# A change to a kernel

A Trainium2 kernel in raw Bass. Each change is traced through the code before it is run; then its result is given, and at the end why.

## The inputs

From the reference program:

~~~python
kernel_name = 'mk_xattn_ffn_d2_seqx_r4_7c2863'
~~~

The reference program's inputs, by name, type and shape:

~~~text
x: float32 [8, 256, 256]
ctx_768: float32 [8, 256, 192]
mask_BxS2_bf1: bool [8, 256]
L0_xattn_Wq: float32 [256, 256]
L0_xattn_Wk: float32 [192, 256]
L0_xattn_Wv: float32 [192, 256]
L0_xattn_Wo: float32 [256, 256]
L0_ffn_norm_gamma: float32 [256]
L0_ffn_slot_norm_gamma: float32 [256]
L0_ffn_slot_embeds: float32 [8, 128, 256]
L0_ffn_w1: float32 [8, 256, 1024]
L0_ffn_b1: float32 [8, 1024]
L0_ffn_w2: float32 [8, 1024, 256]
L0_ffn_b2: float32 [8, 256]
L1_xattn_w_q: float32 [256, 1024]
L1_xattn_w_k: float32 [192, 1024]
L1_xattn_w_v: float32 [192, 1024]
L1_xattn_w_out: float32 [1024, 256]
L1_xattn_b_out: float32 [256]
L1_ffn_W_r: float32 [256, 256]
L1_ffn_W_k: float32 [256, 256]
L1_ffn_W_v: float32 [256, 256]
L1_ffn_mu_r: float32 [256]
L1_ffn_mu_k: float32 [256]
~~~

## The kernel

This version passes the check below. Parts that the changes do not touch are left out, as marked.

~~~python
from contextlib import ExitStack
import concourse.bass as bass
from concourse import mybir
F32 = mybir.dt.float32
F32R = mybir.dt.float32r
U8 = mybir.dt.uint8
I32 = mybir.dt.int32
ALU = mybir.AluOpType
ACT = mybir.ActivationFunctionType
AX = mybir.AxisListType
P = 128
MASKED = 2.0 ** 100
# ... lines 13 to 18 left out
def terms(a_hi, a_lo, b_hi, b_lo):
    return ((a_hi, b_hi), (a_lo, b_hi), (a_hi, b_lo))
def halves(bank):
    return bank.rearrange("p (a n) -> p a n", a=2)
# ... lines 23 to 28 left out
        self.half = sb(f"{name}_half", [P, n], I32)
        self.root = sb(f"{name}_root", [P, 3, n], F32)
        self.step = sem(f"{name}_step")
class Buffers:
    def __init__(self, sb, sem, i, KC, N, D):
        NT, DT = N // P, D // P
# ... lines 35 to 70 left out
def xattn_ffn_kernel(nc, a, out):
    B, N, D = a["x"].shape
    C = a["ctxT"].shape[1]
    KC = C // 2
    H = 16
    HD0 = D // H
    A1 = a["w_q"].shape[1]
    HD1 = A1 // H
    E, S, _ = a["slots"].shape
    HID = a["w1"].shape[2]
    NT = N // P
    DT = D // P
# ... lines 83 to 89 left out
    HT = HID // P
    HP = H // 2
    BH = B // 2
    assert N == 256 and D == 256 and S == P and HD0 == 16 and HD1 == 64 and B == 8 and HT == 8
    x1_dram = nc.dram_tensor("x1_dram", (B, P, NT, D), F32, kind="Internal").ap()
    slots_dram = nc.dram_tensor("slots_dram", (E, P, DT, B, S), F32, kind="Internal").ap()
    comb_dram = nc.dram_tensor("comb_dram", (B, P, E, N), F32, kind="Internal").ap()
    eo_dram = nc.dram_tensor("eo_dram", (E, P, B, D), F32, kind="Internal").ap()
    with ExitStack() as ctx:
        place = ExitStack()
        def sb(name, shape, dt):
            return place.enter_context(nc.sbuf_tensor(name, shape, dt))
        def sem(name):
            return ctx.enter_context(nc.semaphore(name))
# ... lines 104 to 110 left out
        u1 = Buffers(sb, sem, "_1", KC, N, D)
        slot_norm = Norm(sb, sem, "slot_norm", E)
# ... lines 113 to 116 left out
        wk0 = sb("wk0", [KC, 2, 2, 2 * D], F32R)
        wv0 = sb("wv0", [KC, 2, 2, D], F32R)
        wo0 = sb("wo0", [P, 2, G, D], F32R)
        snT = sb("snT", [P, 2, DT, M], F32R)
        rT_hi = sb("rT_hi", [P, DT, N], F32R)
        rT_lo = sb("rT_lo", [P, DT, N], F32R)
# ... lines 123 to 140 left out
        with ExitStack() as sub:
            raw0 = sub.enter_context(nc.sbuf_tensor("raw0", [P, 3584], F32))
            slot_raw = sub.enter_context(nc.sbuf_tensor("slot_raw", [P, E, D], F32))
        comb = sb("comb", [P, NT, M], F32)
        comb_stat = sb("comb_stat", [P, 3, NT], F32)
# ... lines 146 to 159 stand in the diff
        eo = sb("eo", [P, 2, 2, 2, D], F32)
        place.close()
# ... lines 162 to 174 stand in the diff
        x2 = sb("x2", [P, NT, D], F32)
        x2_bias = sb("x2_bias", [P, NT, D], F32)
        x2_res = sb("x2_res", [P, NT, D], F32)
        x3n = sb("x3n", [P, NT, D], F32)
        x3 = sb("x3", [P, NT, D], F32)
        b_out = sb("b_out_sb", [P, D], F32)
        mu = sb("mu_sb", [P, 2, 2, DT], F32)
        xs = sb("xs", [P, DT, N + 1], F32)
        gate = sb("gate", [P, NT, D], F32)
        scratch = sb("scratch", [P, 2, DT, N], F32)
        ka_hi = sb("ka_hi", [P, DT, N], F32R)
        ka_lo = sb("ka_lo", [P, DT, N], F32R)
        y_out = sb("y_out", [P, NT, D], F32)
        comb_s = sb("comb_s", [P, 2, E // 2, N], F32R)
        eo_s = sb("eo_s", [P, 2, E // 2, D], F32R)
        v1_hi = sb("v1_hi", [P, NT, A1], F32R)
        v1_lo = sb("v1_lo", [P, NT, A1], F32R)
        mixed = sb("mixed", [P, 2, DT, N], F32)
# ... lines 193 to 199 stand in the diff
        small_loaded = sem("small_loaded")
        consts_made = sem("consts_made")
        w0_hi = sem("w0_hi")
        w0_lo = sem("w0_lo")
# ... lines 204 to 222 left out
        sl_loaded = sem("sl_loaded")
        w1_loaded = sem("w1_loaded")
        w2_loaded = sem("w2_loaded")
        b_loaded = sem("b_loaded")
        e_hi = sem("e_hi")
        e_lo_dve = sem("e_lo_dve")
        e_lo_pool = sem("e_lo_pool")
        h_ready = sem("h_ready")
        gelu_done = sem("gelu_done")
        h_hi_made = sem("h_hi_made")
# ... lines 233 to 239 stand in the diff
        tables_loaded = sem("tables_loaded")
        tables_made = sem("tables_made")
        comb_loaded = sem("comb_loaded")
        eo_loaded = sem("eo_loaded")
# ... lines 244 to 261 left out
        block = ctx.enter_context(nc.Block())
        NU1 = H + PAIRS
        SPLIT_STEPS = (0, 1, 3, 4)
        HU = 2 * HT
        NSPLIT = 10
        def at(b, per, k):
            return b * per + max(k, 0)
        def end_part(engine, i):
            engine.drain().then_inc(part_done[i], 1)
            engine.wait_ge(part_done[i], 5)
# ... lines 272 to 277 left out
        def since(v):
            return max(v, 0) if isinstance(v, int) else v
        def pe_unit_transposes(pe, w, u, m):
            pe.wait_ge(w.norm_ready, since(u + 1))
            pe.wait_ge(w.prob_lo_ready, since(u - 1))
# ... lines 283 to 300 left out
        def act_unit_exp(act, w, u, m):
# ... lines 302 to 304 left out
            for q in range(2):
                last = nc.scalar.activation(w.ex[:, m, q, :], halves(ps_s[:, m % 2, :])[:, q, :], ACT.Exp,
                                            bias=w.neg_max[:, m, q:q + 1], accum_out=w.row_sum[:, m, q:q + 1])
# ... lines 308 to 322 left out
        def dve_lo(dst, full, hi):
            return nc.vector.tensor_tensor(dst, full, hi.bitcast(F32), ALU.subtract)
# ... lines 325 to 381 left out
        def base_of(uses, b):
# ... lines 383 to 385 left out
            for i in range(3):
                before, own, after = count(i, 1), count(i, 0), count(i, -1)
# ... lines 388 to 401 left out
        RAW = {"wq0": slice(0, 1024), "wk0": slice(1024, 2048), "wv0": slice(2048, 2560), "wo0": slice(2560, 3584)}
# ... lines 403 to 420 left out
        def part1_pe(pe):
# ... lines 422 to 436 left out
            def use_g(b, has, n):
# ... lines 438 to 450 left out
                elif kind in ("q", "k"):
                    if kind == "k":
                        pe.wait_ge(w.ctx_lo_made, b + off + 1)
                    wt, src_hi, src_lo = (wq0, w.xT_hi, w.xT_lo) if kind == "q" else (wk0, w.ctxT_hi, w.ctxT_lo)
                    for i2 in range(2):
                        cols = slice((2 * int(k) + i2) * P, (2 * int(k) + i2 + 1) * P)
                        prods = [p for c in range(2) for p in terms(wt[:, 0, c, cols], wt[:, 1, c, cols],
# ... lines 458 to 460 left out
                elif kind == "v":
                    cols = slice(int(k) * P, int(k) * P + P)
                    for t in range(NT):
                        tt = slice(t * P, t * P + P)
                        prods = [p for c in range(2) for p in terms(w.ctxT_hi[:, c, tt], w.ctxT_lo[:, c, tt],
# ... lines 466 to 468 left out
                elif kind == "logit":
                    t, half = int(k) % 2, int(k) // 2
                    tt, m = slice(t * P, t * P + P), slice(half * 512, half * 512 + 512)
                    prods = [p for c in range(DT) for p in terms(rT_hi[:, c, tt], rT_lo[:, c, tt],
# ... lines 473 to 500 left out
            def product(b, has, n):
# ... lines 502 to 524 left out
                else:
# ... lines 526 to 534 left out
                    for d in range(DT):
                        dd = slice(d * P, d * P + P)
                        prods = [p for t in range(NT) for p in terms(xr_hi[:, t, dd], xr_lo[:, t, dd],
# ... lines 538 to 560 left out
        def part1_act(act):
# ... lines 562 to 567 left out
            def copy_g(b, has, n):
# ... lines 569 to 594 left out
                elif kind == "logit":
                    t, half = int(k) % 2, int(k) // 2
# ... lines 597 to 660 left out
        def part1_dve(dve):
# ... lines 662 to 684 left out
            for i, (name, wt, kp, scale, loaded) in enumerate((("wq0", wq0, P, HD0 ** -0.5, wq0_loaded),
# ... lines 686 to 688 left out
                full = raw0[0:kp, RAW[name]]
                hi = wt[:, 0, :, :].rearrange("p c n -> p (c n)")
                lo = wt[:, 1, :, :].rearrange("p c n -> p (c n)")
# ... lines 692 to 831 left out
        def part1_sp(sp):
# ... lines 833 to 843 left out
            def move_half(b, batch, has, j):
# ... lines 845 to 849 left out
                for i in range(GH):
                    rows, hh = slice(RH * i, RH * i + RH), slice(2 * GH * j + i, 2 * GH * (j + 1), GH)
                    for dst, at_row, src in ((q_rows, 0, q_mix), (q_rows, RH, q_mix), (k_rows, 0, k_hi), (k_rows, RH, k_lo)):
                        sp.dma_start(dst[at_row:at_row + RH, hh, :].bitcast(F32), src[rows, gg, :].bitcast(F32)).then_inc(qk_moved[j], 16)
                sp.dma_start(k_rows[2 * RH:2 * RH + 1, 2 * GH * j:2 * GH * (j + 1), :].bitcast(F32),
                             mask_bias[0:1, batch, :].bitcast(F32).unsqueeze(1).to_broadcast([1, 2 * GH, N])).then_inc(qk_moved[j], 16)
            sp.wait_ge(mask_made, 1)
            def turn(b, has):
                if 1 in has:
                    sp.wait_ge(w.xn_made, b + 1)
                    sp.sem_inc(sp_passed, 1)
                    sp.dma_start(w.x_in[:, :, :], a["x"][b + 1, :, :].rearrange("(t p) d -> p t d", p=P)).then_inc(w.x_loaded, 16)
                    sp.wait_ge(w.ctx_lo_made, b + 1)
                    sp.sem_inc(sp_passed, 1)
# ... lines 864 to 867 left out
                if -1 in has:
                    sp.wait_ge(w.sum_taken, b)
                    sp.sem_inc(sp_passed, 1)
                    sp.dma_start(x1_dram[b - 1, :, :, :], x1[:, :, :]).then_inc(x1_stored, 16)
                if 0 in has:
                    sp.wait_ge(w.sum_taken, b)
                    sp.sem_inc(sp_passed, 1)
# ... lines 875 to 879 left out
        def split_pieces():
            def w1_piece(i):
                cols = slice(i * 2 * P, (i + 1) * 2 * P)
                return w1_raw[:, :, cols], w1_s[:, 0, :, cols], w1_s[:, 1, :, cols]
            def w2_piece(i):
                rows = slice(2 * i, 2 * i + 2)
                return w2_raw[:, rows, :], w2_s[:, 0, rows, :], w2_s[:, 1, rows, :]
            def sl_piece(i):
                cols = slice(i * 512, i * 512 + 512)
                return sl_raw[:, :, cols], sl_s[:, 0, :, cols], sl_s[:, 1, :, cols]
            pieces = [(sl_loaded, sl_piece(0))]
            for i in range(4):
                pieces += [(w1_loaded, w1_piece(i)), (w2_loaded, w2_piece(i))]
            return pieces + [(sl_loaded, sl_piece(1))]
# ... lines 894 to 1002 stand in the diff
               a["w_q"].rearrange("(c p) n -> p c n", c=2), HD1 ** -0.5),
              (wk1[:, :, :, :].rearrange("p s c n -> p s (c n)"), eo_flat, KC, 2,
               a["w_k"].rearrange("(c p) n -> p c n", c=2), 1.0),
              (wv1[:, :, :, :].rearrange("p s c n -> p s (c n)"), comb_flat, KC, 2,
               a["w_v"].rearrange("(c p) n -> p c n", c=2), 1.0),
              (wo1[:, :, :, :].rearrange("p s c n -> p s (c n)"), eo_flat, P, HP,
# ... lines 1009 to 1014 stand in the diff
            (11, 1): ("mix_k", -1, 1, 0), (12, 0): ("mix_r", -1, 0, 1), (12, 1): ("pair0", 1, 1, 1),
            (13, 1): ("v0", 1, 1, 1), (14, 0): ("mix_v", -1, 0, 1), (14, 1): ("pair1", 1, 1, 1),
            (15, 0): ("v1", 1, 1, 1)}
        def unit3(b, n):
            if isinstance(b, int) and ((b <= 0 and n < 0) or b < 0 or (b == B and n >= 0)):
                return None
            return b * H + n
        def pair_of(n):
            return ((n - 6) // 2, 0) if n >= 6 else ((n + H - 6) // 2, -1)
        def has_pair(b, off):
# ... lines 1025 to 1031 stand in the diff
                if use is None:
                    return
                name, off, _, by_act, by_dve = use
                pe.wait_ge(w.g_hi, by_act)
                pe.wait_ge(w.g_lo, by_dve)
                nb = b + off
                if name[:7] == "experts":
                    half = int(name[7])
                    pe.wait_ge(cs_lo, nb * PAIRS + 2 * half + 2)
                    pe.wait_ge(es_lo, nb * PAIRS + 2 * half + 2)
                    for t in range(NT):
                        tt = slice(t * P, t * P + P)
                        for e in range(E // 2):
                            for k, (l, r) in enumerate(terms(comb_s[:, 0, e, tt], comb_s[:, 1, e, tt],
                                                             eo_s[:, 0, e, :], eo_s[:, 1, e, :])):
                                last = nc.tensor.matmul(halves(ps_g)[:, t, :], l, r, start=e == 0 and k == 0,
                                                        stop=e == E // 2 - 1 and k == 2)
                elif name[0] == "v":
                    t, half = int(name[1]) % 2, int(name[1]) // 2
                    pe.wait_ge(w.ctx_lo_made, nb + 1)
                    tt, m = slice(t * P, t * P + P), slice(half * 512, half * 512 + 512)
                    prods = [p for c in range(2) for p in terms(w.ctxT_hi[:, c, tt], w.ctxT_lo[:, c, tt],
                                                                wv1[:, 0, c, m], wv1[:, 1, c, m])]
                    for k, (l, r) in enumerate(prods):
                        last = nc.tensor.matmul(ps_g, l, r, start=k == 0, stop=k == 5)
                elif name[:4] == "pair":
                    p = int(name[4])
                    pe.wait_ge(w.ctx_lo_made, nb + 1)
                    cols = slice(p * P, p * P + P)
                    for i, (wt, hi, lo) in enumerate(((wq1, w.xT_hi, w.xT_lo), (wk1, w.ctxT_hi, w.ctxT_lo))):
                        prods = [x for c in range(2) for x in terms(wt[:, 0, c, cols], wt[:, 1, c, cols],
# ... lines 1063 to 1071 left out
                elif name == "mix_k":
                    pe.wait_ge(mix_lo_made, nb + 1)
                    for m in range(DT):
                        mm = slice(m * P, m * P + P)
                        prods = [x for c in range(DT) for x in terms(wf[:, 0, 1, c, mm], wf[:, 1, 1, c, mm],
# ... lines 1077 to 1079 left out
                else:
                    if name == "mix_v":
                        pe.wait_ge(ka_lo_made, nb + 1)
                    i, hi, lo = (0, mix_hi[:, 0], mix_lo[:, 0]) if name == "mix_r" else (2, ka_hi, ka_lo)
                    for t in range(NT):
                        tt = slice(t * P, t * P + P)
                        prods = [x for c in range(DT) for x in terms(hi[:, c, tt], lo[:, c, tt],
# ... lines 1087 to 1090 left out
            def scores(b, has, n):
# ... lines 1092 to 1097 left out
                pe.wait_ge(w.exp_ready, since(unit3(b, n) - 1))
# ... lines 1099 to 1105 left out
            def product(b, has, n):
# ... lines 1107 to 1109 left out
                if h % 2 == 0:
                    pe.wait_ge(w.oT_lo_ready, since(nb * HP + p - 1))
# ... lines 1112 to 1115 left out
                cols = slice(p * P, p * P + P)
                prods = [x for k in range(NT) for x in terms(v1_hi[:, k, cols], v1_lo[:, k, cols],
                                                             w.prob_hi[:, n % 2, k, :], w.prob_lo[:, n % 2, k, :])]
                for k, (l, r) in enumerate(prods):
                    last = nc.tensor.matmul(halves(ps_o[:, p % 2, :])[:, h % 2, :], l, r, start=k == 0, stop=k == 5)
                last.then_inc(w.pv_done, 1)
            def turn(b, has):
                for n in range(H):
# ... lines 1124 to 1128 left out
                    if n % 2 == 1:
                        p, off = pair_of(n - 1)
                        if has_pair(b, off):
                            pe_out_proj(pe, w, b + off, p, HP, wo1)
                    if unit3(b, n - 4) is not None:
                        product(b, has, n - 4)
                    use_g(b, has, (n, 1))
# ... lines 1136 to 1145 stand in the diff
                    return
                name, off, number, _, _ = use
                nb = b + off
                act.wait_ge(w.g_ready, number + 1)
                if name[0] == "v":
                    t, half = int(name[1]) % 2, int(name[1]) // 2
                    act.wait_ge(w.pv_done, since(nb * H - (H // 2 if half == 0 else 0)))
                    nc.scalar.activation(v1_hi[:, t, half * 512:half * 512 + 512], ps_g, ACT.Copy).then_inc(w.g_hi, 1)
                elif name[:4] == "pair":
                    p = int(name[4])
                    act.wait_ge(w.scores_ready, since(nb * H + 2 * p - 2))
                    nc.scalar.activation(qk_hi[:, p % 2, :, :], halves(ps_g), ACT.Copy).then_inc(w.g_hi, 1)
                elif name == "xT":
                    nc.scalar.activation(w.xT_hi[:, :, :], halves(ps_g), ACT.Copy).then_inc(w.g_hi, 1)
                elif name == "shift":
                    act.wait_ge(mix_made, nb)
                    nc.scalar.activation(xs[:, :, 1:N + 1], halves(ps_g), ACT.Copy).then_inc(w.g_hi, 1)
# ... lines 1163 to 1165 left out
            def turn(b, has):
                for n in range(H):
# ... lines 1168 to 1170 left out
                    if n % 2 == 0:
                        p, off = pair_of(n)
                        if has_pair(b, off):
                            act.wait_ge(w.pv_done, (b + off) * H + 2 * p + 2)
                            act.wait_ge(w.oproj_done, since((b + off) * HP + p - 1))
# ... lines 1176 to 1182 left out
                    if n in SPLIT_STEPS and 1 in has:
                        c = SPLIT_STEPS.index(n)
                        ee, to = slice(2 * c, 2 * c + 2), slice(2 * (c % 2), 2 * (c % 2) + 2)
# ... lines 1186 to 1190 left out
                        nc.scalar.activation(comb_s[:, 0, to, :], comb_raw[:, ee, :], ACT.Copy).then_inc(cs_hi, 1)
                        act.wait_ge(eo_loaded, b * 16 + 32)
                        nc.scalar.activation(eo_s[:, 0, to, :], eo_raw[:, ee, :], ACT.Copy).then_inc(cs_hi, 1)
                    if n == 9 and -1 in has:
                        act.wait_ge(mix_made, b)
                        act.wait_ge(w.g_ready, base_of(USES3, b)[0])
                        nc.scalar.activation(mix_hi[:, :, :, :], mixed[:, :, :, :], ACT.Copy).then_inc(mix_hi_made, 1)
                    if n == 11 and 1 in has:
# ... lines 1199 to 1201 left out
                        nc.scalar.activation(w.ctxT_hi[:, :, :], w.ctxT[:, :, :], ACT.Copy).then_inc(w.ctx_hi_made, 1)
                    if n == 13 and -1 in has:
                        act.wait_ge(ksq_done, b)
                        nc.scalar.activation(ka_hi[:, :, :], scratch[:, 1, :, :], ACT.Copy).then_inc(ka_hi_made, 1)
# ... lines 1206 to 1208 left out
                if -1 in has:
                    act.wait_ge(out_made, b)
                    act.dma_start(out[b - 1, :, :].rearrange("(t p) d -> p t d", p=P), y_out[:, :, :]).then_inc(out_stored, 16)
            turns(act, turn)
# ... lines 1213 to 1223 stand in the diff
                nc.vector.tensor_scalar(mu[:, i, 1, :], mu[:, i, 0, :], -1.0, 1.0, ALU.mult, ALU.add).then_inc(tables_made, 1)
            def read_g(b, has, key):
                use = use_of(USES3, b, has, key)
                if use is None or not USES3[key][3]:
                    return
                name, off, number, by_act, _ = use
# ... lines 1230 to 1234 left out
                if name == "experts0":
                    dve.wait_ge(w.x_loaded, nb * 16 + 16)
                    dve.wait_ge(x2_made, nb)
                    nc.vector.tensor_tensor(x2_half[:, :, :], halves(ps_g), w.x_in[:, :, :], ALU.add).then_inc(w.g_lo, 1)
                elif name == "experts1":
                    dve.wait_ge(x2_biased, nb)
                    dve.wait_ge(w.g_lo, use_of(USES3, b, has, (1, 1))[4] + 1)
                    nc.vector.tensor_tensor(x2[:, :, :], halves(ps_g), x2_half[:, :, :], ALU.add).then_inc(w.g_lo, 1)
                elif name[0] == "v":
                    t, half = int(name[1]) % 2, int(name[1]) // 2
                    m = slice(half * 512, half * 512 + 512)
                    dve_lo(v1_lo[:, t, m], ps_g, v1_hi[:, t, m]).then_inc(w.g_lo, 1)
                elif name[:4] == "pair":
                    p = int(name[4])
                    dve_lo(qk_lo[:, p % 2, :, :], halves(ps_g), qk_hi[:, p % 2, :, :]).then_inc(w.g_lo, 1)
                elif name == "xT":
                    dve_lo(w.xT_lo[:, :, :], halves(ps_g), w.xT_hi[:, :, :]).then_inc(w.g_lo, 1)
                elif name == "mix_r":
                    dve.wait_ge(out_made, nb)
                    nc.vector.tensor_scalar(gate[:, :, :], halves(ps_g), -1.0, EXP_MAX, ALU.mult, ALU.min).then_inc(w.g_lo, 1)
                else:
                    dve.wait_ge(gate_step, nb * 2 + 2)
                    nc.vector.tensor_tensor(gate[:, :, :], halves(ps_g), gate[:, :, :], ALU.mult).then_inc(w.g_lo, 1)
            def turn(b, has):
                for n in range(H):
# ... lines 1260 to 1321 left out
                    if n == 12 and -1 in has:
                        dve.wait_ge(w.g_hi, use_of(USES3, b, has, (11, 1))[3] + 1)
                        nc.vector.tensor_tensor(scratch[:, 1, :, :], scratch[:, 0, :, :], scratch[:, 0, :, :],
                                                ALU.mult).then_inc(ksq_done, 1)
                    if n == 13 and -1 in has:
                        dve.wait_ge(gate_exp, b)
                        nc.vector.tensor_scalar(gate[:, :, :], gate[:, :, :], 1.0, None, ALU.add).then_inc(gate_step, 1)
# ... lines 1329 to 1331 left out
                    if n == 15 and -1 in has:
                        dve.wait_ge(w.g_lo, use_of(USES3, b, has, (14, 0))[4] + 1)
                        dve.wait_ge(out_stored, b * 16 - 16)
                        nc.vector.tensor_tensor(y_out[:, :, :], gate[:, :, :], x3[:, :, :], ALU.add).then_inc(out_made, 1)
            turns(dve, turn)
        def part3_pool(pool):
            w = u3
            pool.wait_ge(tables_loaded, 32)
            def turn(b, has):
                for n in range(H):
                    if unit3(b, n - 1) is not None:
                        pool_unit_norm(pool, w, unit3(b, n - 1), (n - 1) % 4)
                    if n in SPLIT_STEPS and 1 in has:
                        c = SPLIT_STEPS.index(n)
                        ee, to = slice(2 * c, 2 * c + 2), slice(2 * (c % 2), 2 * (c % 2) + 2)
                        pool.wait_ge(cs_hi, (b + 1) * 2 * PAIRS + 2 * c + 2)
                        nc.gpsimd.tensor_tensor(eo_s[:, 1, to, :], eo_raw[:, ee, :], eo_s[:, 0, to, :].bitcast(F32),
                                                ALU.subtract).then_inc(es_lo, 1)
                    if n == 1 and 0 in has:
                        pool.wait_ge(x2_made, b + 1)
                        pool.wait_ge(x2_moved, b)
                        nc.gpsimd.tensor_tensor(x2_bias[:, :, :], x2[:, :, :],
                                                b_out[:, :].unsqueeze(1).to_broadcast([P, NT, D]),
                                                ALU.add).then_inc(x2_biased, 1)
                    if n == 9 and -1 in has:
                        pool.wait_ge(mix_hi_made, b)
                        nc.gpsimd.tensor_tensor(mix_lo[:, :, :, :].rearrange("p i c n -> p (i c n)"),
                                                mixed[:, :, :, :].rearrange("p i c n -> p (i c n)"),
                                                mix_hi[:, :, :, :].rearrange("p i c n -> p (i c n)").bitcast(F32),
                                                ALU.subtract).then_inc(mix_lo_made, 1)
                    if n == 11 and 1 in has:
                        pool.wait_ge(w.ctx_hi_made, b + 2)
                        nc.gpsimd.tensor_tensor(w.ctxT_lo[:, :, :], w.ctxT[:, :, :], w.ctxT_hi[:, :, :].bitcast(F32),
                                                ALU.subtract).then_inc(w.ctx_lo_made, 1)
                    if n == 13 and -1 in has:
                        pool.wait_ge(ka_hi_made, b)
                        nc.gpsimd.tensor_tensor(ka_lo[:, :, :], scratch[:, 1, :, :], ka_hi[:, :, :].bitcast(F32),
                                                ALU.subtract).then_inc(ka_lo_made, 1)
# ... lines 1370 to 1383 stand in the diff
                    sp.sem_inc(sp_passed, 1)
                    sp.dma_start(w.x_in[:, :, :], x1_dram[b + 1, :, :, :]).then_inc(w.x_loaded, 16)
                    sp.wait_ge(cs_lo, (b + 1) * PAIRS)
                    sp.sem_inc(sp_passed, 1)
                    sp.dma_start(comb_raw[:, :, :], comb_dram[b + 1, :, :, :]).then_inc(comb_loaded, 16)
                    sp.wait_ge(es_lo, (b + 1) * PAIRS)
                    sp.sem_inc(sp_passed, 1)
                    sp.dma_start(eo_raw[:, :, :], eo_dram[:, :, b + 1, :].rearrange("e p d -> p e d")).then_inc(eo_loaded, 16)
                    sp.wait_ge(w.ctx_lo_made, b + 1)
                    sp.sem_inc(sp_passed, 1)
# ... lines 1394 to 1397 left out
        def _(pe):
            part1_pe(pe)
            end_part(pe, 0)
            part2_pe(pe)
# ... lines 1402 to 1404 left out
        def _(act):
            part1_act(act)
            end_part(act, 0)
            part2_act(act)
# ... lines 1409 to 1411 left out
        def _(dve):
# ... lines 1413 to 1418 left out
        def _(pool):
# ... lines 1420 to 1425 left out
        def _(sp):
# ... lines 1427 to 1431 left out
def kernel(**inputs):
# ... lines 1433 to 1444 left out
    b1 = i["L0_ffn_b1"]
# ... lines 1446 to 1479 left out
~~~

## The check

Each version is built for the chip and then run in the instruction-level simulator with its race detector on. The run must end, and the outputs must be finite and agree with the reference within bounds. A version can fail by a data race, a semaphore race, a deadlock, NaN or inf, wrong values, a read of memory that it has not written, or a refusal by the build. The simulator fills memory that was never written with NaN and refuses most reads of bytes that still belong to an earlier tile. The race detector takes semaphore waits and drains, with what follows from them, as order. Queue order serves between TensorE's matmuls and transposes, except in the row-tile case below; on another engine it does not order a compute instruction's write after an earlier compute instruction's read, whatever the distance. It also counts as data races, when nothing orders them, two engines on one PSUM bank and 32-partition quadrant, reads included; two matmuls from different row tiles of one tiling mode into one bank and quadrant; and two Pool instructions in which different Q7 cores both read or both write the same 16 partitions, the cores being counted from each operand's start partition. A wait on an engine's compute instruction covers its earlier compute instructions. Most reads of SBUF or PSUM bytes last written under another tensor's name are refused, padding included.

## Change 1, to the kernel above

~~~diff
--- before.py
+++ after.py
@@ -146,14 +146,23 @@
         combT = sb("combT", [P, E, N], F32)
         slot_out = sb("slot_out", [P, PAIRS, DT, N], F32)
         place.close()
+        def both(name, shape, dt):
+            return ctx.enter_context(nc.sbuf_tensor(name, shape, dt))
+        wq1 = both("wq1", [P, 2, DT, A1], F32R)
+        wk1 = both("wk1", [KC, 2, 2, A1], F32R)
+        wv1 = both("wv1", [KC, 2, 2, A1], F32R)
+        wo1 = both("wo1", [P, 2, HP, D], F32R)
+        wf = both("wf_sb", [P, 2, 3, DT, D], F32R)
+        comb_raw = both("comb_raw", [P, E, N], F32)
+        eo_raw = both("eo_raw", [P, E, D], F32)
         w1_raw = sb("w1_raw", [P, DT, HID], F32)
         w2_raw = sb("w2_raw", [P, HT, D], F32)
         sl_raw = sb("sl_raw", [P, DT, B * S], F32)
         w1_s = sb("w1_s", [P, 2, DT, HID], F32R)
         w2_s = sb("w2_s", [P, 2, HT, D], F32R)
         sl_s = sb("sl_s", [P, 2, DT, B * S], F32R)
-        b1_sb = sb("b1_sb", [P, HT], F32)
-        b2_sb = sb("b2_sb", [P, D], F32)
+        b1_sb = sb("b1_sb", [P, E, HT], F32)
+        b2_sb = sb("b2_sb", [P, E, D], F32)
         h_raw = sb("h_raw", [P, 2, 512], F32)
         h_hi = sb("h_hi", [P, 4, 512], F32R)
         h_lo = sb("h_lo", [P, 4, 512], F32R)
@@ -162,13 +171,6 @@
         u3 = Buffers(sb, sem, "_3", KC, N, D)
         x2_norm = Norm(sb, sem, "x2_norm", NT)
         x3_norm = Norm(sb, sem, "x3_norm", NT)
-        wq1 = sb("wq1", [P, 2, DT, A1], F32R)
-        wk1 = sb("wk1", [KC, 2, 2, A1], F32R)
-        wv1 = sb("wv1", [KC, 2, 2, A1], F32R)
-        wo1 = sb("wo1", [P, 2, HP, D], F32R)
-        wf = sb("wf_sb", [P, 2, 3, DT, D], F32R)
-        comb_raw = sb("comb_raw", [P, E, N], F32)
-        eo_raw = sb("eo_raw", [P, E, D], F32)
         qk_hi = sb("qk_hi", [P, 2, 2, N], F32R)
         qk_lo = sb("qk_lo", [P, 2, 2, N], F32R)
         x2_half = sb("x2_half", [P, NT, D], F32)
@@ -193,7 +195,7 @@
         mix_hi = sb("mix_hi", [P, 2, DT, N], F32R)
         mix_lo = sb("mix_lo", [P, 2, DT, N], F32R)
         place.close()
-        dve_passed, sp_passed = sem("dve_passed"), sem("sp_passed")
+        dve_passed, sp_passed, act_passed = sem("dve_passed"), sem("sp_passed"), sem("act_passed")
         part_done = [sem(f"part_done{i}") for i in range(2)]
         wq0_loaded, wk0_loaded, wv0_loaded, wo0_loaded = (sem(f"{n}0_loaded") for n in ("wq", "wk", "wv", "wo"))
         slots_loaded = sem("slots_loaded")
@@ -233,7 +235,7 @@
         h_lo_made = sem("h_lo_made")
         eo_part = sem("eo_part")
         eo_made = sem("eo_made")
-        eo_stored = sem("eo_stored")
+        eo_stored = [sem(f"eo_stored{i}") for i in range(2)]
         raw_loaded = [sem("raw_loaded0"), sem("raw_loaded1")]
         w3_hi = sem("w3_hi")
         w3_lo = sem("w3_lo")
@@ -894,109 +896,6 @@
         PIECES = split_pieces()
         h_banks = [ps_s[:, 0, :], ps_s[:, 1, :], ps_t[:, 0, :], ps_t[:, 1, :]]
         eo_banks = [ps_o, ps_yg]
-        def part2_pe(pe):
-            with pe.Fori(0, E) as e:
-                for n in range(HU + 2):
-                    if n < HU:
-                        half, hc = n // HT, n % HT
-                        if n == 0:
-                            pe.wait_ge(e_lo_dve, at(e, 2, 2))
-                        elif n < HT and n % 2 == 0:
-                            pe.wait_ge(e_lo_pool, at(e, 8, n))
-                        elif n == HT:
-                            pe.wait_ge(e_lo_pool, at(e, 8, 8))
-                        pe.wait_ge(gelu_done, at(e, HU, n - 3))
-                        cols, m = slice(hc * P, hc * P + P), slice(half * 512, half * 512 + 512)
-                        prods = [p for c in range(DT) for p in terms(w1_s[:, 0, c, cols], w1_s[:, 1, c, cols],
-                                                                     sl_s[:, 0, c, m], sl_s[:, 1, c, m])]
-                        for k, (l, r) in enumerate(prods):
-                            last = nc.tensor.matmul(h_banks[n % 4], l, r, start=k == 0, stop=k == 5)
-                        last.then_inc(h_ready, 1)
-                    if n >= 2:
-                        u = n - 2
-                        half, hc = u // HT, u % HT
-                        pe.wait_ge(h_lo_made, at(e, HU, u + 1))
-                        if hc % 2 == 0 and half == 0:
-                            pe.wait_ge(e_lo_pool, at(e, 8, hc + 1))
-                        if hc == 0:
-                            pe.wait_ge(eo_made, at(e, 4, 0))
-                        for i in range(BH):
-                            ss = slice(i * S, i * S + S)
-                            for k, (l, r) in enumerate(terms(h_hi[:, u % 4, ss], h_lo[:, u % 4, ss],
-                                                             w2_s[:, 0, hc, :], w2_s[:, 1, hc, :])):
-                                last = nc.tensor.matmul(halves(eo_banks[half][:, i // 2, :])[:, i % 2, :], l, r,
-                                                        start=hc == 0 and i % 2 == 0 and k == 0,
-                                                        stop=hc == HT - 1 and k == 2, skip_group_check=True)
-                        last.then_inc(eo_part, 1)
-        def part2_act(act):
-            def split_hi(e, i):
-                loaded, (full, hi, _) = PIECES[i]
-                act.wait_ge(loaded, at(e, 16, 16))
-                act.wait_ge(h_ready, at(e, HU, 0))
-                act.wait_ge(eo_part, at(e, HU, 0))
-                nc.scalar.activation(hi, full, ACT.Copy).then_inc(e_hi, 1)
-            with act.Fori(0, E) as e:
-                for i in range(3):
-                    split_hi(e, i)
-                for n in range(HU):
-                    if n == 0:
-                        act.wait_ge(b_loaded, at(e, 32, 32))
-                    act.wait_ge(h_ready, at(e, HU, n + 1))
-                    act.wait_ge(h_lo_made, at(e, HU, n - 1))
-                    nc.scalar.activation(h_raw[:, n % 2, :], h_banks[n % 4], ACT.Gelu,
-                                         bias=b1_sb[:, n % HT:n % HT + 1]).then_inc(gelu_done, 1)
-                    if n + 3 < NSPLIT:
-                        split_hi(e, n + 3)
-                for half in range(2):
-                    act.wait_ge(eo_made, at(e, 4, 2 * half + 2))
-                    act.dma_start(eo_dram_of(e)[:, half * BH:half * BH + BH, :],
-                                  eo[:, half, :, :, :].rearrange("p a i d -> p (a i) d")).then_inc(eo_stored, 16)
-            act.wait_ge(eo_stored, 16 * 2 * E)
-        def eo_dram_of(e):
-            return eo_dram[e, :, :, :]
-        def part2_dve(dve):
-            with dve.Fori(0, E) as e:
-                for i in range(2):
-                    _, (full, hi, lo) = PIECES[i]
-                    dve.wait_ge(e_hi, at(e, NSPLIT, i + 1))
-                    dve_lo(lo, full, hi).then_inc(e_lo_dve, 1)
-                for n in range(HU + 3):
-                    if n < HU:
-                        dve.wait_ge(gelu_done, at(e, HU, n + 1))
-                        dve.wait_ge(eo_part, at(e, HU, n - 3))
-                        nc.vector.tensor_copy(h_hi[:, n % 4, :], h_raw[:, n % 2, :]).then_inc(h_hi_made, 1)
-                        dve.wait_ge(h_hi_made, at(e, HU, n + 1))
-                        dve_lo(h_lo[:, n % 4, :], h_raw[:, n % 2, :], h_hi[:, n % 4, :]).then_inc(h_lo_made, 1)
-                    if n in (HT + 2, HU + 2):
-                        half = (n - 2) // HT - 1
-                        dve.wait_ge(eo_part, at(e, HU, HT * (half + 1)))
-                        dve.wait_ge(eo_stored, at(e, 32, 0))
-                        dve.wait_ge(b_loaded, at(e, 32, 32))
-                        for i in range(2):
-                            nc.vector.tensor_tensor(eo[:, half, i, :, :], halves(eo_banks[half][:, i, :]),
-                                                    b2_sb[:, :].unsqueeze(1).to_broadcast([P, 2, D]),
-                                                    ALU.add).then_inc(eo_made, 1)
-        def part2_pool(pool):
-            with pool.Fori(0, E) as e:
-                for i in range(2, NSPLIT):
-                    _, (full, hi, lo) = PIECES[i]
-                    pool.wait_ge(e_hi, at(e, NSPLIT, i + 1))
-                    nc.gpsimd.tensor_tensor(lo, full, hi.bitcast(F32), ALU.subtract).then_inc(e_lo_pool, 1)
-        def part2_sp(sp):
-            with sp.Fori(0, E) as e:
-                sp.wait_ge(e_lo_pool, at(e, 8, 0))
-                sp.sem_inc(sp_passed, 1)
-                sp.wait_ge(e_lo_dve, at(e, 2, 0))
-                sp.sem_inc(sp_passed, 1)
-                sp.dma_start(sl_raw[:, :, :], slots_dram[e, :, :, :, :].rearrange("p t b s -> p t (b s)")).then_inc(sl_loaded, 16)
-                sp.dma_start(w1_raw[:, :, :], a["w1"][e, :, :].rearrange("(c p) n -> p c n", p=P)).then_inc(w1_loaded, 16)
-                sp.dma_start(w2_raw[:, :, :], a["w2"][e, :, :].rearrange("(h p) n -> p h n", p=P)).then_inc(w2_loaded, 16)
-                sp.wait_ge(eo_made, at(e, 4, 0))
-                sp.sem_inc(sp_passed, 1)
-                sp.wait_ge(gelu_done, at(e, HU, 0))
-                sp.sem_inc(sp_passed, 1)
-                sp.dma_start(b1_sb[:, :], a["b1"][e, :, :]).then_inc(b_loaded, 16)
-                sp.dma_start(b2_sb[:, :], a["b2"][e, :].partition_broadcast(P)).then_inc(b_loaded, 16)
         comb_flat = comb_raw[:, :, :].rearrange("p e n -> p (e n)")
         eo_flat = eo_raw[:, :, :].rearrange("p e n -> p (e n)")
         W3 = ((wq1[:, :, :, :].rearrange("p s c n -> p s (c n)"), comb_flat, P, 2,
@@ -1009,6 +908,180 @@
                a["w_out"].rearrange("(c p) n -> p c n", c=HP), 1.0),
               (wf[:, :, :, :, :].rearrange("p s i c n -> p s (i c n)"), comb_flat, P, 6,
                a["wf"].rearrange("i (c p) n -> p (i c) n", c=2), 1.0))
+        W3_UNITS = tuple(range(5, 15))
+        def weight_piece(k):
+            wt, place_, kp, _, _, scale = W3[k // 2]
+            n = wt.shape[2] // 2
+            cols = slice((k % 2) * n, (k % 2) * n + n)
+            return wt[:, 0, cols], wt[:, 1, cols], place_[0:kp, cols], scale
+        def act_weight_hi(act, k):
+            hi, _, raw, scale = weight_piece(k)
+            act.wait_ge(raw_loaded[k // 2 % 2], 16 * (k // 4 + 1))
+            nc.scalar.activation(hi, raw, ACT.Copy, scale=scale).then_inc(w3_hi, 1)
+        def dve_weight_lo(dve, k):
+            hi, lo, raw, scale = weight_piece(k)
+            dve.wait_ge(w3_hi, k + 1)
+            nc.vector.scalar_tensor_tensor(lo, raw, scale, hi.bitcast(F32), ALU.mult, ALU.subtract).then_inc(w3_lo, 1)
+        def sp_weight(sp, i):
+            wt, place_, kp, chunks, src, _ = W3[i]
+            if i > 1:
+                sp.wait_ge(w3_lo, 2 * i - 2)
+            sp.dma_start(place_[0:kp, 0:wt.shape[2]].rearrange("p (c n) -> p c n", c=chunks), src).then_inc(raw_loaded[i % 2], 16)
+        EARLY = {12: 0, 13: 1, 14: 2}
+        def experts(engine, expert):
+            expert(0, True, True)
+            with engine.Fori(1, E - 1) as e:
+                expert(e, True, True)
+            expert(E - 1, True, False)
+            expert(E, False, False)
+        def part2_pe(pe):
+            def hidden(e, n):
+                half, hc = n // HT, n % HT
+                if n == 0:
+                    pe.wait_ge(e_lo_dve, e * 2 + 2)
+                elif n < HT and n % 2 == 0:
+                    pe.wait_ge(e_lo_pool, e * 8 + n)
+                elif n == HT:
+                    pe.wait_ge(e_lo_pool, e * 8 + 8)
+                pe.wait_ge(gelu_done, since(e * HU + n - 3))
+                cols, m = slice(hc * P, hc * P + P), slice(half * 512, half * 512 + 512)
+                prods = [p for c in range(DT) for p in terms(w1_s[:, 0, c, cols], w1_s[:, 1, c, cols],
+                                                             sl_s[:, 0, c, m], sl_s[:, 1, c, m])]
+                for k, (l, r) in enumerate(prods):
+                    last = nc.tensor.matmul(h_banks[n % 4], l, r, start=k == 0, stop=k == 5)
+                last.then_inc(h_ready, 1)
+            def output(e, u):
+                half, hc = u // HT, u % HT
+                pe.wait_ge(h_lo_made, e * HU + u + 1)
+                if hc % 2 == 0 and half == 0:
+                    pe.wait_ge(e_lo_pool, e * 8 + hc + 1)
+                if hc == 0:
+                    pe.wait_ge(eo_made, e * 4 + 2 * half - (2 if half else 2) if not isinstance(e, int) else max(e * 4 + 2 * half - 2, 0))
+                for i in range(BH):
+                    ss = slice(i * S, i * S + S)
+                    for k, (l, r) in enumerate(terms(h_hi[:, u % 4, ss], h_lo[:, u % 4, ss],
+                                                     w2_s[:, 0, hc, :], w2_s[:, 1, hc, :])):
+                        last = nc.tensor.matmul(halves(eo_banks[half][:, i // 2, :])[:, i % 2, :], l, r,
+                                                start=hc == 0 and i % 2 == 0 and k == 0,
+                                                stop=hc == HT - 1 and k == 2, skip_group_check=True)
+                last.then_inc(eo_part, 1)
+            def expert(e, own, following):
+                for n in range(HU if own else 2):
+                    if own:
+                        hidden(e, n)
+                    if n >= 2:
+                        output(e, n - 2)
+                    elif not isinstance(e, int) or e > 0:
+                        output(e - 1, n - 2 + HU)
+            experts(pe, expert)
+        def part2_act(act):
+            def split_hi(e, i):
+                loaded, (full, hi, _) = PIECES[i]
+                act.wait_ge(loaded, e * 16 + 16)
+                if i == 0:
+                    act.wait_ge(h_ready, since(e * HU - HT))
+                elif i == 1:
+                    act.wait_ge(h_ready, since(e * HU - HT + 2))
+                elif i == 2:
+                    act.wait_ge(eo_part, since(e * HU - HT + 2))
+                else:
+                    act.wait_ge(h_ready, e * HU)
+                    act.wait_ge(eo_part, e * HU)
+                nc.scalar.activation(hi, full, ACT.Copy).then_inc(e_hi, 1)
+            for i in range(3):
+                split_hi(0, i)
+            act.wait_ge(b_loaded, 32)
+            def expert(e, own, following):
+                for n in range(HU if own else 0):
+                    act.wait_ge(h_ready, e * HU + n + 1)
+                    act.wait_ge(h_lo_made, since(e * HU + n - 1))
+                    act.sem_inc(act_passed, 1)
+                    nc.scalar.activation(h_raw[:, n % 2, :], h_banks[n % 4], ACT.Gelu,
+                                         bias=b1_sb[:, e, n % HT:n % HT + 1]).then_inc(gelu_done, 1)
+                    if n + 3 < NSPLIT:
+                        split_hi(e, n + 3)
+                    if n in EARLY and following:
+                        split_hi(e + 1, EARLY[n])
+                    if n in W3_UNITS and not following:
+                        act_weight_hi(act, W3_UNITS.index(n))
+            experts(act, expert)
+        def part2_dve(dve):
+            def split_lo(e, i):
+                _, (full, hi, lo) = PIECES[i]
+                dve.wait_ge(e_hi, e * NSPLIT + i + 1)
+                dve_lo(lo, full, hi).then_inc(e_lo_dve, 1)
+            for i in range(2):
+                split_lo(0, i)
+            dve.wait_ge(b_loaded, 32)
+            def outputs(e, half):
+                dve.wait_ge(eo_part, e * HU + HT * (half + 1))
+                dve.wait_ge(eo_stored[half], e * 16)
+                for i in range(2):
+                    nc.vector.tensor_tensor(eo[:, half, i, :, :], halves(eo_banks[half][:, i, :]),
+                                            b2_sb[:, e, :].unsqueeze(1).to_broadcast([P, 2, D]),
+                                            ALU.add).then_inc(eo_made, 1)
+            def expert(e, own, following):
+                for n in range(HU if own else 3):
+                    if own:
+                        dve.wait_ge(gelu_done, e * HU + n + 1)
+                        dve.wait_ge(eo_part, since(e * HU + n - 3))
+                        nc.vector.tensor_copy(h_hi[:, n % 4, :], h_raw[:, n % 2, :]).then_inc(h_hi_made, 1)
+                        dve.wait_ge(h_hi_made, e * HU + n + 1)
+                        dve_lo(h_lo[:, n % 4, :], h_raw[:, n % 2, :], h_hi[:, n % 4, :]).then_inc(h_lo_made, 1)
+                    if n == HT + 2:
+                        outputs(e, 0)
+                    if n == 2 and (not isinstance(e, int) or e > 0):
+                        outputs(e - 1, 1)
+                    if n in EARLY and EARLY[n] < 2 and following:
+                        split_lo(e + 1, EARLY[n])
+                    if n in W3_UNITS and own and not following:
+                        dve_weight_lo(dve, W3_UNITS.index(n))
+            experts(dve, expert)
+        def part2_pool(pool):
+            def split_lo(e, i):
+                _, (full, hi, lo) = PIECES[i]
+                pool.wait_ge(e_hi, e * NSPLIT + i + 1)
+                nc.gpsimd.tensor_tensor(lo, full, hi.bitcast(F32), ALU.subtract).then_inc(e_lo_pool, 1)
+            split_lo(0, 2)
+            def expert(e, own, following):
+                for i in range(3, NSPLIT if own else 0):
+                    split_lo(e, i)
+                if following:
+                    split_lo(e + 1, 2)
+            experts(pool, expert)
+        def part2_sp(sp):
+            def load(e):
+                sp.wait_ge(e_lo_pool, e * 8)
+                sp.sem_inc(sp_passed, 1)
+                sp.wait_ge(e_lo_dve, e * 2)
+                sp.sem_inc(sp_passed, 1)
+                sp.dma_start(sl_raw[:, :, :], slots_dram[e, :, :, :, :].rearrange("p t b s -> p t (b s)")).then_inc(sl_loaded, 16)
+                sp.dma_start(w1_raw[:, :, :], a["w1"][e, :, :].rearrange("(c p) n -> p c n", p=P)).then_inc(w1_loaded, 16)
+                sp.dma_start(w2_raw[:, :, :], a["w2"][e, :, :].rearrange("(h p) n -> p h n", p=P)).then_inc(w2_loaded, 16)
+            def store(e, half):
+                sp.wait_ge(eo_made, e * 4 + 2 * half + 2)
+                sp.sem_inc(sp_passed, 1)
+                sp.dma_start(eo_dram[e, :, half * BH:half * BH + BH, :],
+                             eo[:, half, :, :, :].rearrange("p a i d -> p (a i) d")).then_inc(eo_stored[half], 16)
+            load(0)
+            sp.dma_start(b1_sb[:, :, :], a["b1"].rearrange("e p h -> p e h")).then_inc(b_loaded, 16)
+            sp.dma_start(b2_sb[:, :, :].rearrange("p e d -> p (e d)"),
+                         a["b2"].rearrange("e d -> (e d)").partition_broadcast(P)).then_inc(b_loaded, 16)
+            sp_weight(sp, 0)
+            sp_weight(sp, 1)
+            def expert(e, own, following):
+                if not isinstance(e, int) or e > 0:
+                    store(e - 1, 1)
+                if following:
+                    load(e + 1)
+                if own:
+                    store(e, 0)
+                if own and not following:
+                    for i in range(2, len(W3)):
+                        sp_weight(sp, i)
+            experts(sp, expert)
+            sp.wait_ge(eo_stored[0], 16 * E)
+            sp.wait_ge(eo_stored[1], 16 * E)
         USES3 = {(2 * p - 4, 1): (f"pair{p}", 0, 1, 1) for p in range(2, HP)} | {
             (1, 1): ("experts0", 1, 0, 1), (3, 1): ("v2", 0, 1, 1), (5, 1): ("experts1", 1, 0, 1),
             (7, 1): ("shift", -1, 1, 0), (9, 1): ("v3", 0, 1, 1), (11, 0): ("xT", 1, 1, 1),
@@ -1025,7 +1098,7 @@
             return not isinstance(b, int) or 0 <= b + off < B
         def part3_pe(pe):
             w = u3
-            pe.wait_ge(w3_lo, len(W3))
+            pe.wait_ge(w3_lo, 2 * len(W3))
             pe.wait_ge(tables_made, 3)
             def use_g(b, has, key):
                 use = use_of(USES3, b, has, key)
@@ -1136,10 +1209,6 @@
             turns(pe, turn)
         def part3_act(act):
             w = u3
-            for i, (wt, place_, kp, _, _, scale) in enumerate(W3):
-                n = wt.shape[2]
-                act.wait_ge(raw_loaded[i % 2], 16 * (i // 2 + 1))
-                nc.scalar.activation(wt[:, 0, :], place_[0:kp, 0:n], ACT.Copy, scale=scale).then_inc(w3_hi, 1)
             def copy_g(b, has, key):
                 use = use_of(USES3, b, has, key)
                 if use is None or not USES3[key][2]:
@@ -1213,11 +1282,6 @@
             act.wait_ge(out_stored, 16 * B)
         def part3_dve(dve):
             w = u3
-            for i, (wt, place_, kp, _, _, scale) in enumerate(W3):
-                n = wt.shape[2]
-                dve.wait_ge(w3_hi, i + 1)
-                nc.vector.scalar_tensor_tensor(wt[:, 1, :], place_[0:kp, 0:n], scale, wt[:, 0, :].bitcast(F32),
-                                               ALU.mult, ALU.subtract).then_inc(w3_lo, 1)
             dve.wait_ge(tables_loaded, 32)
             nc.vector.memset(xs[:, :, 0:1], 0.0).then_inc(tables_made, 1)
             for i in range(2):
@@ -1370,14 +1434,8 @@
             turns(pool, turn)
         def part3_sp(sp):
             w = u3
-            for i, (_, place_, kp, chunks, src, _) in enumerate(W3):
-                n = W3[i][0].shape[2]
-                if i > 1:
-                    sp.wait_ge(w3_lo, i - 1)
-                sp.dma_start(place_[0:kp, 0:n].rearrange("p (c n) -> p c n", c=chunks), src).then_inc(raw_loaded[i % 2], 16)
             sp.dma_start(mu[:, :, 0, :], a["mu"]).then_inc(tables_loaded, 16)
             sp.dma_start(b_out[:, :], a["b_out"].partition_broadcast(P)).then_inc(tables_loaded, 16)
-            sp.wait_ge(w3_lo, len(W3))
             def turn(b, has):
                 if 1 in has:
                     sp.wait_ge(x2_made, b + 1)
~~~

### Trace

1. The diff, hunk by hunk:
- SBUF layout: wq1, wk1, wv1, wo1, wf, comb_raw and eo_raw move onto `ctx` below the part 2 tensors. b1_sb and b2_sb gain an E axis.
- The same seven names leave the part 3 list.
- Semaphore act_passed is added.
- eo_stored becomes a list of two.
- The old part 2 functions are removed.
- New helpers: W3_UNITS, weight_piece, act_weight_hi, dve_weight_lo, sp_weight, EARLY, experts. New part 2 bodies for PE, ACT, DVE, Pool and SP, with the weight splitting inside the last expert.
- part3_pe waits for `2 * len(W3)`. The W3 loops leave part3_act, part3_dve and part3_sp.

2. Space. E is 8 (four SPLIT_STEPS, two experts each), A1 = 1024, HID = 1024.
- Kept tensors: 4 × 16384 + 12288 + 8192 + 8192 = 94208 bytes.
- Part 2: raws 24576, splits 49152, b1 256, b2 8192, h_raw 4096, h_hi and h_lo 16384, eo 8192, giving 110848.
- Sum 205056. The Trainium skill's SBUF page gives about 208 KiB usable, so about 7,800 bytes stay for the tensors of left-out lines 104 to 110. Their size is not printed, so the total cannot be finished; no overflow is shown.

3. Names and bytes. Do part 3 reads of wq1 and the others meet bytes under another name? They are allocated on `ctx` before w1_raw, so the second `place.close()` does not free them. sp_weight writes comb_raw and eo_raw before ACT reads them, and ACT and DVE write both halves of each weight. Part 1 tensors on the same bytes end at `end_part`. This closes.

4. Expert pipelining on PE. Expert 0: `output(e - 1, ...)` is skipped for n = 0, 1. For e = 3, n = 0: e_lo_dve ≥ 8, gelu_done ≥ 45, and output(2, 14) waits h_lo_made ≥ 47. At output(3, 0), eo_made ≥ 10 is 2·4 + 2, the half 0 outputs of expert 2; at half 1, eo_made ≥ 12 covers expert 2 entirely. The tail expert(8, False, False) gives output(7, 14) and (7, 15). Counts are right.

5. Early splits. May ACT overwrite split data still in use? At n = 12 of expert e, split_hi(e+1, 0) waits h_ready ≥ 16e + 8, so every half 0 use of `sl_piece(0)` is done. Piece 1 waits 16e + 10, past hc = 0, 1 of half 1. Piece 2 waits eo_part ≥ 16e + 10, past w2 rows 0 and 1. DVE and Pool follow through e_hi. load(e+1) waits e_lo_pool ≥ 8(e+1) and e_lo_dve ≥ 2(e+1), which cover all ten raw reads. No race here.

6. eo stores. outputs(e, half) waits `eo_stored[half]` ≥ 16e, and each semaphore has one DMA in flight. In expert 0, SP issues load(1) once Pool has split piece 9 (ACT n = 6), then store(0, 0) waits eo_made ≥ 2. Expert 1 begins with store(0, 1), waiting eo_made ≥ 4, made by DVE at n = 2 of expert 1; load(1) is already issued, so ACT and PE can reach it. No cycle in these trips.

7. b1_sb and b2_sb: both DMAs increment b_loaded, and ACT and DVE wait 32, the full count. The bias `b1_sb[:, e, ...]` is a [P, 1] operand in SBUF. In range.

8. Weight semaphores. Pieces 0 to 9 fall at n = 5 to 14. Required raw_loaded: pieces 0, 1 need [0] ≥ 16; 2, 3 need [1] ≥ 16; 4, 5 need [0] ≥ 32; 6, 7 need [1] ≥ 32; 8, 9 need [0] ≥ 48. sp_weight(2) waits w3_lo ≥ 2, so comb_raw is free before it is overwritten. The values themselves agree, and no two DMAs are in flight on one of these semaphores.

9. Does SP issue sp_weight(2) in time for piece 4? SP issues weights 0 and 1 before expert 0. The others come in expert(7, True, False), whose order is: store(6, 1); no load; `store(e, 0)`; then `for i in range(2, len(W3)): sp_weight(sp, i)`. store(7, 0) first waits `eo_made` ≥ 7·4 + 0 + 2 = 30.

10. Who raises eo_made to 30? Experts 0 to 6 give 28, the last two from outputs(6, 1) at DVE n = 2 of expert 7. The next two come from `if n == HT + 2: outputs(e, 0)`; HT is asserted 8, so n = 10 of expert 7.

11. Can DVE reach n = 10? At n = 5, 6 it does pieces 0 and 1 (weight 0, loaded). At n = 7, 8 it does pieces 2 and 3 (weight 1, loaded). At n = 9, `dve_weight_lo(dve, W3_UNITS.index(n))` has k = 4 and waits `w3_hi` ≥ 5. That increment is ACT's piece 4, at ACT's n = 9.

12. ACT at n = 9 runs `act.wait_ge(raw_loaded[k // 2 % 2], 16 * (k // 4 + 1))` with k = 4: raw_loaded[0] ≥ 32. Only weight 0 has landed there, so the value is 16. The second 16 comes from sp_weight(2).

13. The circle is: ACT waits for SP's weight 2 load; SP waits in store(7, 0) for eo_made = 30; DVE would raise it at n = 10 but waits at n = 9 for w3_hi = 5; that is ACT's blocked piece. Does another printed increment break it? raw_loaded is incremented only in sp_weight, w3_hi only in act_weight_hi, and eo_made only in outputs. Each engine runs its stream in program order, so DVE's outputs(7, 0) cannot pass its own wait. PE stops too: hidden(7, 13) would need gelu_done ≥ 7·16 + 10, and ACT has stopped after gelu n = 9. The circle is independent of timing.

14. Remaining places. part3_pe's w3_lo ≥ 10 matches ten pieces. Part 3's first comb_raw and eo_raw DMAs would follow the barrier after part 2, so dropping SP's w3_lo wait looks harmless. Widths: wo1 gives 2048 columns, wf 1536, both even and inside 2048.

15. Weighing: steps 4 to 8 show no race or misuse before the last expert, and the unseen SBUF remainder is only a possibility. The cycle of steps 9 to 13 holds on every schedule, at unit 9 of expert 7. The forecast is a deadlock in part 2 among ACT, DVE and SP.

Verdict before the run: it deadlocks (chance of passing: 3 in 100).

### Result

The version deadlocked.

~~~text
DeadlockException: Deadlock detected!
simulate(): machine quiescent with 42 timeline(s) still parked — deadlock:
  core 0 I-10291: parked on SemWait { wait: SyncWait { sync_type: semaphore, id: 151, ant_name: Some("part_done1"), wait_mode: sem_ge_imm, wait_value: Some(5), wait_reg: None }, receive_overhead_ns: 8 }
  core 0 I-10796: parked on SemWait { wait: SyncWait { sync_type: semaphore, id: 193, ant_name: Some("eo_made"), wait_mode: sem_ge_imm, wait_value: Some(30), wait_reg: None }, receive_overhead_ns: 0 }
  core 0 I-2798: parked on SemWait { wait: SyncWait { sync_type: semaphore, id: 191, ant_name: Some("h_lo_made"), wait_mode: sem_ge_imm, wait_value: Some(123), wait_reg: None }, receive_overhead_ns: 29 }
~~~

## Trying a fix

Steps 9 to 13 found this: `eo_made` 30 is SP's `store(7, 0)`, and `h_lo_made` 123 is PE's `output(7, 10)`, stopped behind DVE. The `part_done1` line is an engine at the barrier. The repair must issue `sp_weight(2)` before that store.

~~~diff
--- before.py
+++ after.py
@@ -1075,9 +1075,9 @@
                 if following:
                     load(e + 1)
-                if own:
-                    store(e, 0)
                 if own and not following:
                     for i in range(2, len(W3)):
                         sp_weight(sp, i)
+                if own:
+                    store(e, 0)
             experts(sp, expert)
             sp.wait_ge(eo_stored[0], 16 * E)
~~~

The loads of weights 2, 3 and 4 wait for `w3_lo` of 2, 4 and 6, which DVE reaches at units 6, 8 and 10 without `store(7, 0)`. At unit 10 `outputs(7, 0)` needs only `eo_stored[0]` of 112, from earlier experts; `outputs(7, 1)` uses the other semaphore. No count or space total changes. The remaining risk is a race or wrong value in part 3, or in the left-out lines, that the deadlock hid. Chance of passing: 87 in 100.

The patched version passed the check.

The run confirms the cure: the streams end and the outputs agree, so no race or wrong value was hidden behind the circle in the simulator; the version was not run on a chip. The early weight splitting stays. `store(7, 0)` is now queued behind the loads of weights 2, 3 and 4, the last of which waits for DVE's piece 5, at unit 10.

The printed message lines show the waits of SP and PE; those of ACT and DVE in the circle are read from the code. Two words of the try are too strong. `outputs(7, 0)` does not need "only" `eo_stored[0]`: it also waits for `eo_part` of 120, which PE's `output(7, 7)` raises at n = 9. Nor "must" the load come before the store: with `W3_UNITS` one unit later, piece 4 would fall at unit 10, where DVE runs `outputs(7, 0)` before `dve_weight_lo`, and the circle would open as well.

## Why change 1 failed

The deciding rule comes from the code: each stream runs its waits in order, and no increment outside the circle exists. Before the change, the weight loads stood in `part3_sp` with only `w3_lo` waits among them, and the eo stores were on ACT's queue, in part 2. A chip would hang too; the Trainium skill's hang page lists unsatisfiable semaphore waits as a cause.

The trace in hindsight. The trace's forecast of a deadlock was right, by the true cause; steps 9 to 13 decided it. One detail is false, in step 13: "PE stops too: hidden(7, 13) would need gelu_done ≥ 7·16 + 10". That is 122, and ACT's gelu at n = 9 brings gelu_done to exactly 122, so this wait would be met. PE stops earlier, in output(7, 10) at n = 12. Step 2's open space total is settled: the kernel was built and ran. Steps 2 and 14 rested partly on left-out lines; the patched version's pass bears out step 14's reading that SP's dropped `w3_lo` wait is harmless.

To carry over. When loads are interleaved into another engine's compute loop, check, in every iteration that issues such loads, a special last one included, that the issuing engine's stream issues each load before any wait on a result which the consumers produce only after using that load.
